# A change to a kernel

A Trainium2 kernel in raw Bass. Each change is traced through the code before it is run; then its result is given, and at the end why.

## The inputs

From the reference program:

~~~python
kernel_name = 'mk_decoder_postln_d1_seqx_r8_3b9038'
~~~

The reference program's inputs, by name, type and shape:

~~~text
x: float32 [4, 256, 256]
itok_BxS_13_99985: int32 [4, 256]
ctx_2048: float32 [4, 256, 256]
L0_attn_Wq: float32 [64, 256]
L0_attn_Wk: float32 [64, 256]
L0_attn_Wv: float32 [256, 256]
L0_attn_Wo: float32 [256, 256]
L0_ffn_Wr: float32 [256, 4]
L0_ffn_br: float32 [4]
L0_ffn_Wg: float32 [4, 256, 1024]
L0_ffn_Wu: float32 [4, 256, 1024]
L0_ffn_Wd: float32 [4, 1024, 256]
~~~

## The kernel

This version passes the check below. Parts that the changes do not touch are left out, as marked.

~~~python
from contextlib import ExitStack
import numpy as np
import concourse.bass as bass
from concourse import mybir
ALU = mybir.AluOpType
ACT = mybir.ActivationFunctionType
AX = mybir.AxisListType
F32 = mybir.dt.float32
F32R = mybir.dt.float32r
BF16 = mybir.dt.bfloat16
I32 = mybir.dt.int32
P = 128
D = 256
DK = D // P
BATCH, SEQ = 4, 256
TOKENS = BATCH * SEQ
CHUNKS = TOKENS // P
RANK = 64
E = 4
VOCAB = 12500
PER_EXPERT = VOCAB // E
F = 1024
NQ = 4
FQ = F // NQ
T = (TOKENS + E * (P - 1)) // P
EPS = 1e-5
FAR = float(1 << 20)
LOG, TOK, ROW = D, D + E, 264
XL = D + E
QKW = DK * 2 * RANK
REGION = TOKENS
BLOCKS2 = E * (REGION // P) + 1
PIECE = 512
GU = DK * 2 * FQ
CHUNK = GU + (FQ // P) * D
SLOTS = 3
CW = E + D + E
EARLY = 3
LATE = T - EARLY
SORTED = BATCH - 1
ROUTED = 7
WHOLE1 = -(-(TOKENS - E * (P - 1)) // P)
BLOCKS = E * CHUNKS
GROUPS = [(0, 3), (3, 5), (5, 7), (7, 9), (9, 11)]
ADDED_BY_PE = (T - 2, T - 1)
GROUP_OF = {t: n for n, (a, b) in enumerate(GROUPS) for t in range(a, b)}
GROUP_ENDING = {b - 1: n for n, (a, b) in enumerate(GROUPS)}
def route_kernel(nc, aw, xT_in, x_in, ids_in, wr_in, br_in, ctx_in, ctxn_in, wffn_in, out):
    scr1 = nc.dram_tensor("x1_sorted", (T * P, ROW), F32).ap()
    scr2 = nc.dram_tensor("x2_sorted", (BLOCKS2 * P, ROW), F32).ap()
    with ExitStack() as ctx:
        def sb(name, shape, dt=F32):
            return ctx.enter_context(nc.sbuf_tensor(name, shape, dt))
        def sem(name):
            return ctx.enter_context(nc.semaphore(name))
# ... lines 56 to 61 left out
        rows = sb("rows", [P, T, ROW])
        buf = sb("buf", [P, T, ROW])
        gate = sb("gate", [P, 2, FQ])
        hid = sb("hid", [P, 2, FQ])
        ones_f = sb("ones_f", [P, P])
        wrc = sb("wrc", [P, DK, E])
        br_all = sb("br_all", [P, E])
        logit = sb("logit", [P, T, E])
        nmr = sb("nmr", [P, 2])
        mv2 = sb("mv2", [P, T, 2])
        ve2 = sb("ve2", [P, T])
        rstd2 = sb("rstd2", [P, T])
        nmr2 = sb("nmr2", [P, T])
        padrow = sb("padrow", [P, ROW])
        ident = sb("ident", [P, P])
        below = sb("below", [P, P], BF16)
        ones = sb("ones", [P, P], BF16)
        ids = sb("ids", [P, CHUNKS], I32)
        wr = sb("wr", [P, DK, E])
        br = sb("br", [1, E])
        one_row = sb("one_row", [1, P])
        tile_no = sb("tile_no", [P, T])
        begins = sb("begins", [P, E, CHUNKS])
        ends = sb("ends", [P, E, CHUNKS])
        expert_of = sb("expert_of", [P, BLOCKS])
        expert_from = sb("expert_from", [P, E - 1])
        tile_no1 = sb("tile_no1", [P, T])
        ones32 = sb("ones32", [P, 3 * BLOCKS])
        prio = sb("prio", [P, E])
        mhalf = sb("mhalf", [P, T])
        idf = sb("idf", [P, CHUNKS])
        ge1 = sb("ge1", [P, E + 1, CHUNKS])
        m1 = sb("m1", [P, CHUNKS, E], BF16)
        m1cum = sb("m1cum", [P, CHUNKS + 1, E], BF16)
        pos1 = sb("pos1", [P, CHUNKS, E])
        key1 = sb("key1", [P, CHUNKS])
        moved = sb("moved", [P, CHUNKS])
        slot1 = sb("slot1", [P, CHUNKS], I32)
        m2 = sb("m2", [P, T, E + 1], BF16)
        base8 = sb("base8", [P, T + 2, E + 1], BF16)
        prio2 = sb("prio2", [P, T, E])
        pos2 = sb("pos2", [P, T, E + 1])
        slot2 = sb("slot2", [P, T], I32)
        valid = sb("valid", [P, T])
        nrs2 = sb("nrs2", [P, T])
        whole = sb("whole", [P, BLOCKS])
        nth = sb("nth", [P, BLOCKS])
        flags = sb("flags", [P, 3, BLOCKS])
        count3 = sb("count3", [P, 3, BLOCKS])
        slot_of = sb("slot_of", [P, BLOCKS])
        shift = sb("shift", [P, BLOCKS + 1])
        step_of = sb("step_of", [P, BLOCKS])
        block_no = sb("block_no", [P, T])
        past = sb("past", [P, T, E - 1])
        expert = sb("expert", [P, T])
        off1 = sb("off1", [P, T], I32)
        off2 = sb("off2", [P, T], I32)
        row2 = sb("row2", [P, T], I32)
        outidx = sb("outidx", [P, T], I32)
        negmax = sb("negmax", [P, 2, 2])
        esum = sb("esum", [P, 2, 2])
        rinv = sb("rinv", [P, 2, 2])
        stats = sb("stats", [P, 2, 6])
        mv = sb("mv", [P, 2, 2, 2])
        rstd = sb("rstd", [P, 2, 2])
        lmax = sb("lmax", [P, T])
        lw = sb("lw", [P, T, E + 1])
        lwmax = sb("lwmax", [P, T])
        lexp = sb("lexp", [P, T, E])
        lsum = sb("lsum", [P, T])
        topw = sb("topw", [P, T])
        reach = rows[:, T - 3, 0:CHUNKS * BLOCKS].rearrange("p (c j) -> p c j", c=CHUNKS)
        has_slot = rows[:, T - 2:T, :].rearrange("p t c -> p (t c)")[:, 0:T * BLOCKS].rearrange("p (t j) -> p t j", t=T)
        cut = [0]
        def carve(n):
            cut[0] += n
            return arena[:, cut[0] - n:cut[0]]
        xT = carve(DK * TOKENS).rearrange("p (k n) -> p k n", k=DK)
        awt = carve(DK * (2 * RANK + 2 * D))
        wqk = awt[:, 0:DK * 2 * RANK].rearrange("p (k n) -> p k n", k=DK)
        wv = awt[:, 256:256 + DK * D].rearrange("p (k n) -> p k n", k=DK)
        woT = awt[:, 768:768 + DK * D].rearrange("p (k n) -> p k n", k=DK)
        wvo = carve(DK * D).rearrange("p (k n) -> p k n", k=DK)
        zt = carve(2 * 2 * D).rearrange("p (b c d) -> p b c d", b=2, c=2)
        at = carve(2 * 2 * SEQ).rearrange("p (b i j) -> p b i j", b=2, i=2)
        aT = carve(2 * 2 * SEQ).rearrange("p (b j i) -> p b j i", b=2, j=2)
        qk = carve(2 * 2 * SEQ).rearrange("p (b w i) -> p b w i", b=2, w=2)[0:RANK]
        acc = arena[:, 0:T * D].rearrange("p (t d) -> p t d", t=T)
        is_slot = arena[:, T * D:T * D + T * BLOCKS].rearrange("p (t j) -> p t j", t=T)
        HALF = E * CHUNK
        CTXN, CTX = E * DK * D, E * DK * CW
        phase2 = w_hi[:, HALF + CTXN:HALF + CTXN + CTX + 4 * D].bitcast(F32)
        ctx_f = phase2[:, 0:CTX]
        ctx4 = ctx_f.rearrange("p (e k n) -> p e k n", e=E, k=DK)
        x1T = [phase2[:, CTX + i * D:CTX + (i + 1) * D] for i in range(2)]
        h1T = [phase2[:, CTX + (2 + i) * D:CTX + (3 + i) * D] for i in range(2)]
        ctxn = w_hi[:, HALF:HALF + CTXN].bitcast(F32).rearrange("p (e k f) -> p e k f", e=E, k=DK)
        def x2s(t, part):
            o = t * 2 * D + part * D
            return xr[:, o:o + D]
        bank = [ctx.enter_context(nc.psum_tensor(f"bank{i}", [P, 512], F32)) for i in range(8)]
        pQK, pZ, pS, pT, pR1, pW = bank[0], bank[1], bank[2:4], bank[4], bank[6], bank[7]
        pO = [bank[5], bank[7]]
        pX, pG, pH, pY = [bank[0], bank[7]], [bank[1], bank[5]], bank[2], [bank[3], bank[4]]
        pR = bank[6][:, 0:(T + 2) * (E + 1)].rearrange("p (t e) -> p t e", e=E + 1)
        pWrSum, pBr, pM = bank[5][:, 0:E], bank[5][:, 8:8 + E], pR1[:, 160:160 + E * DK * E]
        fX = [bank[0], bank[7]]
        fA, fH, fY = [bank[1], bank[5]], [bank[2], bank[6]], [bank[3], bank[4]]
        d_aqk, d_avo, d_xT0, d_xT, d_x, d_ids, d_wr = (
            sem(n) for n in ("d_aqk", "d_avo", "d_xT0", "d_xT", "d_x", "d_ids", "d_wr"))
        d_init1, d_init2 = sem("d_init1"), sem("d_init2")
        d_chunk = [sem(f"d_chunk{i}") for i in range(SLOTS)]
        d_rows = [sem(f"d_rows{t}") for t in range(T)]
        d_scat1, d_scat2, d_out = [sem(f"d_scat1_{i}") for i in range(2)], [sem(f"d_scat2_{i}") for i in range(2)], sem("d_out")
        d_ctx = sem("d_ctx")
        consts = sem("consts")
        pad_ready = sem("pad_ready")
        wvo_done, wvo_copied = sem("wvo_done"), sem("wvo_copied")
        m1_ready, r1_done, route1 = sem("m1_ready"), sem("r1_done"), sem("route1")
        qk_done, z_done, s_done, t_done, o_done = (sem(n) for n in ("qk_done", "z_done", "s_done", "t_done", "o_done"))
        qk_copied, z_copied, exp_done, aT_copied = (sem(n) for n in ("qk_copied", "z_copied", "exp_done", "aT_copied"))
        negmax_ready, o_read = sem("negmax_ready"), sem("o_read")
        var_ready, rstd_ready, row_ready = sem("var_ready"), sem("rstd_ready"), sem("row_ready")
        split_hi, split_lo = sem("split_hi"), sem("split_lo")
        dve_step = sem("dve_step")
        x_done, xhi_done, xlo_done, g_done = (sem(n) for n in ("x_done", "xhi_done", "xlo_done", "g_done"))
        silu_done, h_done, ht_done, hhi_done, hlo_done = (
            sem(n) for n in ("silu_done", "h_done", "ht_done", "hhi_done", "hlo_done"))
        y_done, y_read = sem("y_done"), sem("y_read")
        d_ctxn = sem("d_ctxn")
        br_done, wrc_ready, m_done, router = (
            sem(n) for n in ("br_done", "wrc_ready", "m_done", "router"))
        aggr_ready, x1_copied, h1_copied = sem("aggr_ready"), sem("x1_copied"), sem("h1_copied")
        aggr2_ready, rstd2_ready = sem("aggr2_ready"), sem("rstd2_ready")
        pool_step, valid_step, valid_ready = sem("pool_step"), sem("valid_step"), sem("valid_ready")
        y_evicted = sem("y_evicted")
        nrs_ready, shift2_ready = sem("nrs_ready"), sem("shift2_ready")
        x2_ready, nmr_ready = sem("x2_ready"), sem("nmr_ready")
        mask_ready, r_done, slot_ready = (sem(n) for n in ("mask_ready", "r_done", "slot_ready"))
        tables, row_table = sem("tables"), sem("row_table")
        lexp_done, topw_ready = sem("lexp_done"), sem("topw_ready")
        out_ready = sem("out_ready")
        LN1, LN3 = 0, CHUNKS
        PIECES = CHUNK // PIECE
        def pieces_to(n):
            return n * PIECES
        def piece_list(n):
            got = []
            for i in range(PIECES):
                q, e = divmod(n, E)
                o = ((q % 2) * E + e) * CHUNK + i * PIECE
                got.append((stage[:, n % SLOTS, i * PIECE:(i + 1) * PIECE], w_hi[:, o:o + PIECE], w_lo[:, o:o + PIECE]))
            return got
        all_pieces = [(n, i) + p for n in range(NQ * E) for i, p in enumerate(piece_list(n))]
        Q_PIECES = E * PIECES
        ACT_SPLITS = [2, 1, 3, 2, 2, 2]
        POOL_SPLITS = [4, 0, 0, 0, 8]
        assert sum(ACT_SPLITS) == sum(POOL_SPLITS) == Q_PIECES
        share = [0, 1, 1, 2, 1, 2, 1, 2, 1, 1, 0]
        assert sum(share) == Q_PIECES and len(share) == T
        def quarter_pieces(q, t):
            a = q * Q_PIECES + sum(share[:t])
            return range(a, a + share[t])
        CONSTS = 23
        items = [(q, t) for q in range(NQ) for t in range(T)]
        block = ctx.enter_context(nc.Block())
        @block.sync
        def _(sp):
            xT_rows = xT_in.rearrange("p (k n) -> p k n", k=DK)
            def load_chunk(n):
                if n >= SLOTS:
                    sp.wait_ge(split_lo, pieces_to(n - SLOTS + 1))
                sp.dma_start(stage[:, n % SLOTS, :], wffn_in[n]).then_inc(d_chunk[n % SLOTS], 16)
            sp.dma_start(awt[:, 0:QKW], aw[:, 0:QKW]).then_inc(d_aqk, 16)
            sp.dma_start(xT[:, :, 0:SEQ], xT_rows[:, :, 0:SEQ]).then_inc(d_xT0, 16)
            sp.dma_start(awt[:, QKW:], aw[:, QKW:]).then_inc(d_avo, 16)
            sp.dma_start(xT[:, :, SEQ:], xT_rows[:, :, SEQ:]).then_inc(d_xT, 16)
            load_chunk(0)
            sp.dma_start(buf[:, 0:CHUNKS, 0:D], x_in.rearrange("p (c d) -> p c d", c=CHUNKS)).then_inc(d_x, 16)
            sp.wait_ge(pad_ready, 1)
            sp.dma_start(scr1[WHOLE1 * P:T * P, :].rearrange("(p r) c -> p r c", p=P),
                         padrow[:].unsqueeze(1).broadcast_to([P, T - WHOLE1, ROW])).then_inc(d_init1, 16)
            load_chunk(1)
            sp.dma_start(ctxn, ctxn_in.rearrange("p (e k f) -> p e k f", e=E, k=DK)).then_inc(d_ctxn, 16)
            load_chunk(2)
            sp.dma_start(ctx4[:, :, :, E:E + D], ctx_in.rearrange("p (e k d) -> p e k d", e=E, k=DK)).then_inc(d_ctx, 16)
            load_chunk(3)
            pads2 = scr2.rearrange("(p r) c -> p r c", p=P)
            HALF2 = BLOCKS2 // 2
            sp.dma_start(pads2[:, 0:HALF2, :], padrow[:].unsqueeze(1).broadcast_to([P, HALF2, ROW])).then_inc(d_init2, 16)
            def sorted_rows(t):
                sp.dma_start(rows[:, t, :], scr1[t * P:(t + 1) * P, :]).then_inc(d_rows[t], 16)
            sp.wait_ge(d_scat1[0], 16 * 2 * SORTED)
            for t in range(EARLY):
                sorted_rows(t)
            sp.wait_ge(d_scat1[1], 16 * (CHUNKS - 2 * SORTED))
            for t in range(EARLY, T):
                sorted_rows(t)
            sp.dma_start(pads2[:, HALF2:BLOCKS2, :],
                         padrow[:].unsqueeze(1).broadcast_to([P, BLOCKS2 - HALF2, ROW])).then_inc(d_init2, 16)
            for n in range(E, E + SLOTS):
                load_chunk(n)
            def first_row(t):
                return sp.value_load(row2[0:1, t:t + 1], min_val=0, max_val=(BLOCKS2 - 1) * P)
            def routed_row(t, r):
                sp.dma_start(rows[:, t, :], scr2[bass.ds(r, P), :]).then_inc(d_rows[t], 16)
            sp.wait_ge(row_table, 1)
            r = [first_row(t) for t in range(EARLY)]
            sp.wait_ge(d_scat2[0], 16 * ROUTED)
            for t in range(EARLY):
                routed_row(t, r[t])
            sp.wait_ge(row_table, 2)
            r = {t: first_row(t) for t in range(EARLY, EARLY + 2)}
            sp.wait_ge(d_scat2[1], 16 * (T - ROUTED))
            for t in range(EARLY, T):
                if t not in r:
                    r[t] = first_row(t)
                routed_row(t, r[t])
            for n in range(E + SLOTS, NQ * E):
                load_chunk(n)
            sp.wait_ge(d_out, 16 * T)
        @block.gpsimd
        def _(pool):
            def const(ins):
                ins.then_inc(consts, 1)
                const.n += 1
            const.n = 0
            g = nc.gpsimd
            const(g.memset(padrow[:], 0.0))
            const(g.memset(ident[:], 1.0))
            const(g.memset(below[:], 1.0))
            const(g.memset(ones[:], 1.0))
# ... lines 294 to 318 left out
            g.memset(padrow[:, TOK:TOK + 1], FAR).then_inc(pad_ready, 1)
            const(g.affine_select(out=ident[:], in_=ident[:], compare_op=ALU.is_equal, fill=0.0, base=0,
                                  pattern=[[-1, P]], channel_multiplier=1))
            const(g.affine_select(out=below[:], in_=below[:], compare_op=ALU.is_gt, fill=0.0, base=0,
# ... lines 323 to 326 left out
            def split(k):
                _, _, src, hi, lo = all_pieces[k]
                pool.wait_ge(split_hi, k + 1)
                g.tensor_tensor(out=lo, in0=src, in1=hi.bitcast(F32), op=ALU.subtract).then_inc(split_lo, 1)
            def root(n, buf, i):
                pool.wait_ge(var_ready, n + 1)
                g.tensor_tensor(out=rstd[:, buf, i:i + 1], in0=mv[:, buf, i, 1:2], in1=mhalf[:, 0:1],
                                op=ALU.pow).then_inc(rstd_ready, 1)
            def scatter1(c):
                pool.wait_ge(row_ready, c + 1)
                g.indirect_dma_start(out=scr1, out_offset=bass.IndirectOffsetOnAxis(ap=slot1[:, c:c + 1], axis=0),
                                     in_=buf[:, c, :], in_offset=None, bounds_check=T * P - 1,
                                     oob_is_err=False).then_inc(d_scat1[c // (2 * SORTED)], 16)
# ... lines 340 to 354 left out
            def validity():
                for t in range(T):
                    pool.wait_ge(d_rows[t], 16)
                g.tensor_copy(buf[:, :, TOK], rows[:, :, TOK]).then_inc(valid_step, 1)
                g.tensor_scalar(out=valid[:], in0=rows[:, :, TOK], scalar1=float(TOKENS), scalar2=None,
                                op0=ALU.is_lt).then_inc(valid_step, 1)
                pool.wait_ge(valid_step, 2)
                g.tensor_tensor(out=prio2[:], in0=prio[:].unsqueeze(1).broadcast_to([P, T, E]),
                                in1=valid[:].unsqueeze(2).broadcast_to([P, T, E]), op=ALU.mult).then_inc(valid_ready, 1)
            def root2(n):
                a, b = GROUPS[n]
                pool.wait_ge(aggr2_ready, n + 1)
                g.tensor_scalar(out=ve2[:, a:b], in0=mv2[:, a:b, 1], scalar1=EPS, scalar2=None,
                                op0=ALU.add).then_inc(pool_step, 1)
                pool.wait_ge(pool_step, n + 1)
                g.tensor_tensor(out=rstd2[:, a:b], in0=ve2[:, a:b], in1=mhalf[:, a:b],
                                op=ALU.pow).then_inc(rstd2_ready, 1)
            def scatter2(t):
                pool.wait_ge(slot_ready, GROUP_OF[t] + 1)
                pool.wait_ge(x2_ready, t + 1)
                g.indirect_dma_start(out=scr2, out_offset=bass.IndirectOffsetOnAxis(ap=slot2[:, t:t + 1], axis=0),
                                     in_=buf[:, t, :], in_offset=None, bounds_check=E * REGION - 1,
                                     oob_is_err=False).then_inc(d_scat2[t // ROUTED], 16)
            validity()
            root2(0)
            root2(1)
            pool.wait_ge(d_init2, 32)
            for t in range(0, 3):
                scatter2(t)
            root2(2)
            for t in range(3, ROUTED):
                scatter2(t)
            root2(3)
            root2(4)
            for t in range(ROUTED, T):
                scatter2(t)
            for q in range(NQ):
                for t in range(T):
                    if q < NQ - 1:
                        for k in quarter_pieces(q + 1, t):
                            split(k)
            root(LN3, 0, 0)
            for t in range(T):
                if t + 1 < T:
                    root(LN3 + t + 1, (t + 1) % 2, 0)
                pool.wait_ge(out_ready, t + 1)
                g.indirect_dma_start(out=out, out_offset=bass.IndirectOffsetOnAxis(ap=outidx[:, t:t + 1], axis=0),
                                     in_=buf[:, t, 0:D], in_offset=None, bounds_check=TOKENS - 1,
                                     oob_is_err=False).then_inc(d_out, 16)
        @block.tensor
        def _(pe):
            mm, tr = nc.tensor.matmul, nc.tensor.transpose
            def split_mm(dst, xhi, xlo, whi, wlo, start, stop):
                mm(dst, xhi, whi, start=start, stop=False)
                mm(dst, xhi, wlo, start=False, stop=False)
                return mm(dst, xlo, whi, start=False, stop=stop)
            idle_rhs = ones[:].unsqueeze(1).broadcast_to([P, 4, P])
            def idle_products(n):
                for _ in range(n):
                    mm(bank[2][:, :].rearrange("p (a b) -> p a b", a=4), ones[:], idle_rhs, start=True, stop=True)
            def qk_of(b):
                if b >= 1:
                    pe.wait_ge(qk_copied, 2 * b)
                for k in range(DK):
                    last = mm(pQK[:, 0:SEQ], wqk[:, k, :], xT[:, k, b * SEQ:(b + 1) * SEQ],
                              start=k == 0, stop=k == DK - 1)
                last.then_inc(qk_done, 1)
            pe.wait_ge(consts, CONSTS)
            idle_products(2)
            pe.wait_ge(d_aqk, 16)
            pe.wait_ge(d_xT0, 16)
            qk_of(0)
            pe.wait_ge(d_avo, 16)
            for d in range(DK):
                for k in range(DK):
                    last = mm(pW[:, d * D:(d + 1) * D], wv[:, k, d * P:(d + 1) * P], woT[:, k, :],
                              start=k == 0, stop=k == DK - 1)
            last.then_inc(wvo_done, 1)
            pe.wait_ge(consts, CONSTS)
            pe.wait_ge(m1_ready, CHUNKS)
            R1 = pR1[:, 0:CHUNKS * E]
            mm(R1, below[:], m1[:].rearrange("p c e -> p (c e)"), start=True, stop=False)
            mm(R1, ones[:], m1cum[:, 0:CHUNKS, :].rearrange("p c e -> p (c e)"), start=False, stop=True)
            mm(pR1[:, 64:64 + E], ones[:], m1cum[:, CHUNKS, :], start=True, stop=True)
            mm(pR1[:, 72:72 + E], ones[:], m1cum[:, 2 * SORTED, :], start=True, stop=True).then_inc(r1_done, 1)
            pe.wait_ge(d_wr, 32)
            for k in range(DK):
                mm(pWrSum, ones_f[:], wr[:, k, :], start=k == 0, stop=k == DK - 1)
            mm(pBr, one_row[:], br[:], start=True, stop=True).then_inc(br_done, 1)
            def ctx_router():
                pe.wait_ge(d_ctxn, 16)
                pe.wait_ge(wrc_ready, 1)
                pe.wait_ge(route1, 1)
                for e in range(E):
                    for f in range(DK):
                        o = (e * DK + f) * E
                        for k in range(DK):
                            last = mm(pM[:, o:o + E], ctxn[:, e, k, f * P:(f + 1) * P], wrc[:, k, :],
                                      start=k == 0, stop=k == DK - 1)
                last.then_inc(m_done, 1)
            def z_of(b):
                pe.wait_ge(wvo_copied, 1)
                if b >= 1:
                    pe.wait_ge(z_copied, b)
                for i in range(2):
                    for k in range(DK):
                        o = b * SEQ + i * P
                        last = mm(pZ[:, i * D:(i + 1) * D], xT[:, k, o:o + P], wvo[:, k, :],
                                  start=k == 0, stop=k == DK - 1)
                last.then_inc(z_done, 1)
            def scores(b):
                pe.wait_ge(qk_copied, 2 * (b + 1))
                if b >= 2:
                    pe.wait_ge(exp_done, 2 * (b - 1))
                for i in range(2):
                    last = mm(pS[b % 2][:, i * SEQ:(i + 1) * SEQ], qk[:, b % 2, 0, i * P:(i + 1) * P],
                              qk[:, b % 2, 1, :], start=True, stop=True)
                last.then_inc(s_done, 1)
            def turn(b):
                pe.wait_ge(exp_done, 2 * (b + 1))
                if b >= 1:
                    pe.wait_ge(aT_copied, b)
                for j in range(2):
                    for i in range(2):
                        last = tr(pT[:, j * SEQ + i * P:j * SEQ + (i + 1) * P],
                                  at[:, b % 2, i, j * P:(j + 1) * P], ident[:])
                last.then_inc(t_done, 1)
            def mix(b):
                pe.wait_ge(aT_copied, b + 1)
                pe.wait_ge(z_copied, b + 1)
                pe.wait_ge(wrc_ready, 1)
                for i in range(2):
                    if b >= 1:
                        pe.wait_ge(o_read, 2 * (b - 1) + i + 1)
                    for j in range(2):
                        last = mm(pO[i][:, 0:D], aT[:, b % 2, j, i * P:(i + 1) * P],
                                  zt[:, b % 2, j, :], start=j == 0, stop=j == 1)
                    last.then_inc(o_done, 1)
            z_of(0)
            scores(0)
            pe.wait_ge(d_xT, 16)
            qk_of(1)
            z_of(1)
            scores(1)
            for b in range(BATCH):
                turn(b)
                if b + 2 < BATCH:
                    qk_of(b + 2)
                mix(b)
                if b + 2 < BATCH:
                    z_of(b + 2)
                    scores(b + 2)
            ctx_router()
            offs = {}
            def ctx_off(t):
                offs[t] = pe.value_load(off1[0:1, t:t + 1], min_val=0, max_val=(E - 1) * DK * CW)
                return offs[t]
            def tx(t):
                pe.wait_ge(d_rows[t], 16)
                if t >= 2:
                    pe.wait_ge(x1_copied, t - 1)
                for k in range(DK):
                    last = tr(pX[t % 2][:, k * P:(k + 1) * P], rows[:, t, k * P:(k + 1) * P], ident[:])
                last.then_inc(x_done, 1)
            def up(t):
                off = offs[t]
                pe.wait_ge(x1_copied, t + 1)
                if t >= 2:
                    pe.wait_ge(h_done, t - 1)
                for k in range(DK):
                    last = mm(pG[t % 2][:, 0:E + D], x1T[t % 2][:, k * P:(k + 1) * P], ctx_f[:, bass.ds(off + k * CW, E + D)],
                              start=k == 0, stop=k == DK - 1)
                last.then_inc(g_done, 1)
                if t + 1 < T:
                    ctx_off(t + 1)
            def th(t):
                pe.wait_ge(h_done, t + 1)
                if t >= 1:
                    pe.wait_ge(h1_copied, t)
                for k in range(DK):
                    last = tr(pH[:, k * P:(k + 1) * P], hid[:, t % 2, k * P:(k + 1) * P], ident[:])
                last.then_inc(ht_done, 1)
            def down(t):
                if t >= 2:
                    pe.wait_ge(y_read, t - 1)
                if t in ADDED_BY_PE:
                    pe.wait_ge(silu_done, t + 1)
                    mm(pY[t % 2][:, 0:D + E], ident[:], rows[:, t, 0:XL], start=True, stop=False)
                pe.wait_ge(h1_copied, t + 1)
                off = offs.pop(t)
                for k in range(DK):
                    last = mm(pY[t % 2][:, 0:D + E], h1T[t % 2][:, k * P:(k + 1) * P],
                              ctx_f[:, bass.ds(off + (k * CW + E), D + E)],
                              start=k == 0 and t not in ADDED_BY_PE, stop=k == DK - 1)
                last.then_inc(y_done, 1)
            def rank(n):
                a, b = GROUPS[n]
                pe.wait_ge(mask_ready, n + 1)
                mm(pR[:, a:b, :], below[:], m2[:, a:b, :], start=False, stop=False, skip_group_check=True)
                for s in range(a, b):
                    end = T + 2 if s < ROUTED else T + 1
                    last = mm(pR[:, s + 1:end, :], ones[:], m2[:, s:s + 1, :].broadcast_to([P, end - s - 1, E + 1]),
                              start=False, stop=s == T - 1, skip_group_check=True)
                last.then_inc(r_done, 1)
            pe.wait_ge(d_ctx, 16)
            pe.wait_ge(router, 2)
            pe.wait_ge(tables, 1)
            pe.wait_ge(route1, 1)
            mm(pR[:, :, :], ones[:], base8[:], start=True, stop=False, skip_group_check=True)
            pe.wait_ge(o_read, CHUNKS)
            ctx_off(0)
            idle_products(2)
            tx(0)
            for i in range(T + 2):
                if i + 1 < EARLY or EARLY < i + 1 < T:
                    tx(i + 1)
                if i < T:
                    up(i)
                if i + 1 == EARLY:
                    tx(i + 1)
                if 1 <= i <= T:
                    th(i - 1)
                if i == 7:
                    rank(0)
                if i == 9:
                    rank(1)
                if 2 <= i:
                    down(i - 2)
                if i == 10:
                    rank(2)
            idle_products(8)
            rank(3)
            idle_products(3)
            def ftx(t):
                pe.wait_ge(d_rows[t], 32)
                if t >= 2:
                    pe.wait_ge(xlo_done, t - 1)
                for k in range(DK):
                    last = tr(fX[t % 2][:, k * P:(k + 1) * P], rows[:, t, k * P:(k + 1) * P], ident[:])
                last.then_inc(x_done, 1)
            def w_off(j):
                t = items[j][1]
                offs[j] = pe.value_load(off2[0:1, t:t + 1], min_val=0, max_val=(E - 1) * CHUNK)
                return offs[j]
            def fup(j):
                q, t = items[j]
                off = w_off(j)
                if t == 0:
                    pe.wait_ge(split_lo, (q + 1) * Q_PIECES)
                if q == 0:
                    pe.wait_ge(xlo_done, t + 1)
                if j >= 2:
                    pe.wait_ge(h_done, T + j - 1)
                for k in range(DK):
                    w = bass.ds(off + ((q % 2) * E * CHUNK + k * 2 * FQ), 2 * FQ)
                    last = split_mm(fA[j % 2][:, :], x2s(t, 0)[:, k * P:(k + 1) * P], x2s(t, 1)[:, k * P:(k + 1) * P],
                                    w_hi[:, w], w_lo[:, w], k == 0, k == DK - 1)
                last.then_inc(g_done, 1)
            def fth(j):
                pe.wait_ge(h_done, T + j + 1)
                if j >= 2:
                    pe.wait_ge(hlo_done, j - 1)
                for k in range(FQ // P):
                    last = tr(fH[j % 2][:, k * P:(k + 1) * P], hid[:, (T + j) % 2, k * P:(k + 1) * P], ident[:])
                last.then_inc(ht_done, 1)
            def fdown(j):
                q, t = items[j]
                pe.wait_ge(hlo_done, j + 1)
                if j >= 2:
                    pe.wait_ge(y_read, T + j - 1)
                b = j % 2
                off = offs.pop(j)
                for k in range(FQ // P):
                    w = bass.ds(off + ((q % 2) * E * CHUNK + GU + k * D), D)
                    last = split_mm(fY[j % 2][:, 0:D], hT[:, b, 0, k * P:(k + 1) * P], hT[:, b, 1, k * P:(k + 1) * P],
                                    w_hi[:, w], w_lo[:, w], k == 0, k == FQ // P - 1)
                last.then_inc(y_done, 1)
            pe.wait_ge(tables, 2)
            ftx(0)
            rank(4)
            for i in range(len(items) + 2):
                if i == EARLY:
                    fth(i - 1)
                    fdown(i - 2)
                    pe.wait_ge(tables, 3)
                    ftx(i)
                    ftx(i + 1)
                    fup(i)
                else:
                    if i + 1 < T and i + 1 != EARLY:
                        ftx(i + 1)
                    if i < len(items):
                        fup(i)
                    if 1 <= i <= len(items):
                        fth(i - 1)
                    if i >= 2:
                        fdown(i - 2)
        @block.scalar
        def _(act):
            a = nc.scalar.activation
            act.dma_start(ids[:], ids_in).then_inc(d_ids, 16)
            act.dma_start(wr[:], wr_in.rearrange("p (k n) -> p k n", k=DK)).then_inc(d_wr, 16)
            act.dma_start(br[:], br_in).then_inc(d_wr, 16)
            def copy_qk(b):
                act.wait_ge(qk_done, b + 1)
                if b >= 2:
                    act.wait_ge(s_done, b - 1)
                for w in range(2):
                    a(qk[:, b % 2, w, :], pQK[w * RANK:(w + 1) * RANK, 0:SEQ], ACT.Copy).then_inc(qk_copied, 1)
            def copy_z(b):
                act.wait_ge(z_done, b + 1)
                if b >= 2:
                    act.wait_ge(o_done, 2 * (b - 1))
                a(zt[:, b % 2, :, :].rearrange("p c d -> p (c d)"), pZ[:, :], ACT.Copy).then_inc(z_copied, 1)
            def exps(b):
                act.wait_ge(negmax_ready, b + 1)
                if b >= 2:
                    act.wait_ge(t_done, b - 1)
                for i in range(2):
                    a(at[:, b % 2, i, :], pS[b % 2][:, i * SEQ:(i + 1) * SEQ], ACT.Exp, bias=negmax[:, b % 2, i:i + 1],
                      accum_out=esum[:, b % 2, i:i + 1]).then_inc(exp_done, 1)
            def split(k):
                n, _, src, hi, _ = all_pieces[k]
                act.wait_ge(d_chunk[n % SLOTS], 16 * (n // SLOTS + 1))
                if n >= E:
                    act.wait_ge(y_done, T + (n // E - 1) * T)
                a(hi, src, ACT.Copy).then_inc(split_hi, 1)
            act.wait_ge(consts, CONSTS)
            a(gate[:, 0, 0:1], ones_f[:, 0:1], ACT.Exp)
            done = [0]
            def splits(n):
                for _ in range(n):
                    split(done[0])
                    done[0] += 1
            copy_qk(0)
            copy_z(0)
            splits(ACT_SPLITS[0])
            copy_qk(1)
            exps(0)
            copy_z(1)
            splits(ACT_SPLITS[1])
            for b in range(BATCH):
                act.wait_ge(t_done, b + 1)
                if b >= 2:
                    act.wait_ge(o_done, 2 * (b - 1))
                a(aT[:, b % 2, :, :].rearrange("p j i -> p (j i)"), pT[:, :], ACT.Copy).then_inc(aT_copied, 1)
                if b + 1 < BATCH:
                    exps(b + 1)
                if b + 2 < BATCH:
                    copy_qk(b + 2)
                splits(ACT_SPLITS[2 + b])
                if b + 2 < BATCH:
                    copy_z(b + 2)
            assert done[0] == Q_PIECES
            a(gate[:, 0, 0:1], ones_f[:, 0:1], ACT.Silu)
            act.wait_ge(wrc_ready, 1)
            a(ctx4[:, :, :, 0:E], wrc[:].unsqueeze(1).broadcast_to([P, E, DK, E]), ACT.Copy).then_inc(router, 1)
            act.wait_ge(m_done, 1)
            a(ctx4[:, :, :, E + D:CW], pM.rearrange("p (e k n) -> p e k n", e=E, k=DK), ACT.Copy).then_inc(router, 1)
            def x1copy(t):
                act.wait_ge(x_done, t + 1)
                if t >= 2:
                    act.wait_ge(g_done, t - 1)
                a(x1T[t % 2], pX[t % 2][:, 0:D], ACT.Copy).then_inc(x1_copied, 1)
            def silu(t):
                act.wait_ge(g_done, t + 1)
                if t >= 2:
                    act.wait_ge(h_done, t - 1)
                a(rows[:, t, LOG:LOG + E], pG[t % 2][:, 0:E], ACT.Copy)
                a(gate[:, t % 2, :], pG[t % 2][:, E:E + D], ACT.Silu).then_inc(silu_done, 1)
            def h1copy(t):
                act.wait_ge(ht_done, t + 1)
                if t >= 2:
                    act.wait_ge(y_done, t - 1)
                a(h1T[t % 2], pH[:, 0:D], ACT.Copy).then_inc(h1_copied, 1)
            def norm2(t):
                act.wait_ge(shift2_ready, t + 1)
                a(buf[:, t, 0:D], buf[:, t, 0:D], ACT.Identity, bias=nmr2[:, t:t + 1],
                  scale=rstd2[:, t:t + 1]).then_inc(x2_ready, 1)
            def shift2(n):
                s, e = GROUPS[n]
                act.wait_ge(rstd2_ready, n + 1)
                a(nrs2[:, s:e], rstd2[:, s:e], ACT.Copy, scale=-1.0).then_inc(nrs_ready, 1)
                act.wait_ge(nrs_ready, n + 1)
                for t in range(s, e):
                    a(nmr2[:, t:t + 1], mv2[:, t, 0:1], ACT.Identity, scale=nrs2[:, t:t + 1]).then_inc(shift2_ready, 1)
            def evict(t):
                act.wait_ge(y_done, t + 1)
                a(buf[:, t, 0:XL], pY[t % 2][:, 0:XL], ACT.Copy).then_inc(y_evicted, 1)
            SHIFT_AT = {6: 0, 9: 1, 10: 2}
            NORMS_AT = {7: (0, 1), 8: (2,), 9: (3, 4), 10: (5, 6)}
            x1copy(0)
            for i in range(T + 1):
                if i + 1 < EARLY or EARLY < i + 1 < T:
                    x1copy(i + 1)
                if i < T:
                    silu(i)
                if i + 1 == EARLY:
                    x1copy(i + 1)
                if 1 <= i:
                    h1copy(i - 1)
                if i in SHIFT_AT:
                    shift2(SHIFT_AT[i])
                for t in NORMS_AT.get(i, ()):
                    norm2(t)
            for t in ADDED_BY_PE:
                evict(t)
            for n in range(GROUP_OF[ROUTED], len(GROUPS)):
                shift2(n)
                for t in range(*GROUPS[n]):
                    norm2(t)
            def fxhi(t):
                act.wait_ge(x_done, T + t + 1)
                a(x2s(t, 0), fX[t % 2][:, 0:D], ACT.Copy).then_inc(xhi_done, 1)
            def fsilu(j):
                act.wait_ge(g_done, T + j + 1)
                act.wait_ge(h_done, T + j - 1)
                a(gate[:, (T + j) % 2, :], fA[j % 2][:, 0:FQ], ACT.Silu).then_inc(silu_done, 1)
            def fhhi(j):
                act.wait_ge(ht_done, T + j + 1)
                act.wait_ge(y_done, T + j - 1)
                a(hT[:, j % 2, 0, :], fH[j % 2][:, 0:FQ], ACT.Copy).then_inc(hhi_done, 1)
            def norm_row(t):
                act.wait_ge(nmr_ready, t + 1)
                a(buf[:, t, 0:D], buf[:, t, 0:D], ACT.Identity, bias=nmr[:, t % 2:t % 2 + 1],
                  scale=rstd[:, t % 2, 0:1]).then_inc(out_ready, 1)
            fxhi(0)
            for i in range(len(items) + 4):
                if i == EARLY:
                    fhhi(i - 1)
                    fxhi(i)
                    fxhi(i + 1)
                    fsilu(i)
                else:
                    if i + 1 < T and i + 1 != EARLY:
                        fxhi(i + 1)
                    if i < len(items):
                        fsilu(i)
                    if 1 <= i <= len(items):
                        fhhi(i - 1)
                t = i - 4 - (len(items) - T)
                if t >= 0:
                    norm_row(t)
                if i < len(items):
                    q, t = items[i]
# ... lines 800 to 805 left out
        def _(dve):
            v = nc.vector
            steps = [0]
            def step(ins):
                steps[0] += 1
                ins.then_inc(dve_step, 1)
                dve.wait_ge(dve_step, steps[0])
            def per_block(counts):
                return counts.unsqueeze(2).broadcast_to([P, E, CHUNKS])
            def by_expert(row):
                return row.rearrange("p (e c) -> p e c", e=E)
            def running(out, flags):
                step(v.tensor_tensor_scan(out=out, data0=ones32[:, 0:flags.shape[1]], data1=flags, initial=0.0,
                                          op0=ALU.mult, op1=ALU.add))
            def early_flags(counts):
                step(v.tensor_tensor(out=by_expert(whole[:]), in0=per_block(counts), in1=ends[:], op=ALU.is_ge))
                running(nth[:], whole[:])
            def early_chosen():
                step(v.scalar_tensor_tensor(out=flags[:, 0, :], in0=nth[:], scalar=float(EARLY), in1=whole[:],
                                            op0=ALU.is_le, op1=ALU.mult))
# ... lines 826 to 844 left out
            v.tensor_copy(br_all[:], pBr)
            v.scalar_tensor_tensor(out=wrc[:], in0=pWrSum.unsqueeze(1).broadcast_to([P, DK, E]), scalar=-1.0 / D,
                                   in1=wr[:], op0=ALU.mult, op1=ALU.add).then_inc(wrc_ready, 1)
            def maxes(b):
                dve.wait_ge(s_done, b + 1)
                v.tensor_reduce(out=negmax[:, b % 2, :], in_=pS[b % 2][:, :].rearrange("p (i j) -> p i j", i=2),
                                axis=AX.X, op=ALU.max, negate=True).then_inc(negmax_ready, 1)
# ... lines 852 to 885 left out
            def inverse_sums(b):
                dve.wait_ge(exp_done, 2 * (b + 1))
                step(v.reciprocal(rinv[:, b % 2, :], esum[:, b % 2, :]))
            def variance_eps(buf, i):
                return v.scalar_tensor_tensor(out=mv[:, buf, i, 1:2], in0=mv[:, buf, i, 1:2], scalar=EPS,
                                              in1=ones_f[:, 0:1], op0=ALU.add, op1=ALU.mult)
            def row_moments(b, i):
                c = 2 * b + i
                row = buf[:, c, 0:D]
                dve.wait_ge(o_done, c + 1)
                v.scalar_tensor_tensor(out=row, in0=pO[i][:, 0:D], scalar=rinv[:, b % 2, i:i + 1],
                                       in1=row, op0=ALU.mult, op1=ALU.add).then_inc(o_read, 1)
                dve.wait_ge(o_read, c + 1)
                step(v.bn_stats(stats[:, i, :], row))
                step(v.bn_aggr(mv[:, b % 2, i, :], stats[:, i, :]))
                variance_eps(b % 2, i).then_inc(var_ready, 1)
            def row_norm(b, i):
                dve.wait_ge(rstd_ready, LN1 + 2 * b + i + 1)
                row = buf[:, 2 * b + i, 0:D]
                v.scalar_tensor_tensor(out=row, in0=row, scalar=mv[:, b % 2, i, 0:1],
                                       in1=rstd[:, b % 2, i:i + 1].broadcast_to([P, D]),
                                       op0=ALU.subtract, op1=ALU.mult).then_inc(row_ready, 1)
# ... lines 908 to 916 left out
            def hidden(t):
                dve.wait_ge(silu_done, t + 1)
                if t >= 2:
                    dve.wait_ge(ht_done, t - 1)
                v.tensor_tensor(out=hid[:, t % 2, :], in0=pG[t % 2][:, E:E + D], in1=gate[:, t % 2, :],
                                op=ALU.mult).then_inc(h_done, 1)
# ... lines 923 to 956 left out
            def place(n):
                a, b = GROUPS[n]
                dve.wait_ge(mask_ready, n + 1)
                dve.wait_ge(r_done, n + 1)
                step(v.tensor_tensor(out=pos2[:, a:b, :], in0=pR[:, a:b, :], in1=m2[:, a:b, :], op=ALU.mult))
                with nc.allow_low_precision(reason="row numbers below 2^21, exact in the sum's fp32"):
                    v.tensor_reduce(out=slot2[:, a:b], in_=pos2[:, a:b, :], axis=AX.X, op=ALU.add).then_inc(slot_ready, 1)
            def row_tables(a, b):
                w = b - a
                step(v.tensor_tensor(out=is_slot[:, a:b, :], in0=nth[:].unsqueeze(1).broadcast_to([P, w, BLOCKS]),
                                     in1=tile_no[:, 0:w].unsqueeze(2).broadcast_to([P, w, BLOCKS]), op=ALU.is_le))
                step(v.tensor_reduce(out=block_no[:, a:b], in_=is_slot[:, a:b, :], axis=AX.X, op=ALU.add))
                v.scalar_tensor_tensor(out=row2[:, a:b], in0=block_no[:, a:b], scalar=float(P), in1=ones_f[:, 0:w],
                                       op0=ALU.mult, op1=ALU.mult).then_inc(row_table, 1)
                step(v.tensor_tensor(out=past[:, a:b, :], in0=block_no[:, a:b].unsqueeze(2).broadcast_to([P, w, E - 1]),
                                     in1=expert_from[:].unsqueeze(1).broadcast_to([P, w, E - 1]), op=ALU.is_ge))
                step(v.tensor_reduce(out=expert[:, a:b], in_=past[:, a:b, :], axis=AX.X, op=ALU.add))
                v.scalar_tensor_tensor(out=off2[:, a:b], in0=expert[:, a:b], scalar=float(CHUNK), in1=ones_f[:, 0:w],
                                       op0=ALU.mult, op1=ALU.mult).then_inc(tables, 1)
            def early_tables():
                dve.wait_ge(r_done, GROUP_OF[ROUTED - 1] + 1)
                early_flags(pR[:, T + 1, 0:E])
                row_tables(0, EARLY)
                early_chosen()
            def late_tables():
                step(v.tensor_tensor(out=by_expert(whole[:]), in0=per_block(pR[:, T, 0:E]), in1=begins[:], op=ALU.is_gt))
                step(v.tensor_tensor(out=whole[:], in0=whole[:], in1=flags[:, 0, :], op=ALU.subtract))
                running(nth[:], whole[:])
                row_tables(EARLY, T)
            def fxlo(t):
                dve.wait_ge(xhi_done, t + 1)
                v.tensor_tensor(out=x2s(t, 1), in0=fX[t % 2][:, 0:D], in1=x2s(t, 0).bitcast(F32),
                                op=ALU.subtract).then_inc(xlo_done, 1)
# ... lines 990 to 1018 left out
            def fhidden(j):
                dve.wait_ge(silu_done, T + j + 1)
                dve.wait_ge(ht_done, T + j - 1)
                v.tensor_tensor(out=hid[:, (T + j) % 2, :], in0=fA[j % 2][:, FQ:2 * FQ], in1=gate[:, (T + j) % 2, :],
                                op=ALU.mult).then_inc(h_done, 1)
            def fhlo(j):
                dve.wait_ge(hhi_done, j + 1)
                v.tensor_tensor(out=hT[:, j % 2, 1, :], in0=fH[j % 2][:, 0:FQ],
                                in1=hT[:, j % 2, 0, :].bitcast(F32), op=ALU.subtract).then_inc(hlo_done, 1)
            def fsum(j):
                q, t = items[j]
                dve.wait_ge(y_done, T + j + 1)
                if q == 0:
                    v.tensor_copy(acc[:, t, :], fY[j % 2][:, 0:D]).then_inc(y_read, 1)
                elif q < NQ - 1:
                    v.tensor_tensor(out=acc[:, t, :], in0=fY[j % 2][:, 0:D], in1=acc[:, t, :],
                                    op=ALU.add).then_inc(y_read, 1)
                if q == NQ - 2:
                    dve.wait_ge(y_read, T + j + 1)
                    step(v.scalar_tensor_tensor(out=acc[:, t, :], in0=acc[:, t, :], scalar=topw[:, t:t + 1],
                                                in1=rows[:, t, 0:D], op0=ALU.mult, op1=ALU.add))
            def gates():
                dve.wait_ge(lexp_done, 1)
                step(v.reduce_sum(lsum[:], lexp[:], AX.X))
                step(v.reciprocal(topw[:], lsum[:]))
                step(v.tensor_copy(outidx[:], rows[:, :, TOK]))
            def finish(t):
                dve.wait_ge(y_done, T + len(items) - T + t + 1)
                r = buf[:, t, 0:D]
                v.scalar_tensor_tensor(out=r, in0=fY[(len(items) - T + t) % 2][:, 0:D], scalar=topw[:, t:t + 1],
                                       in1=acc[:, t, :], op0=ALU.mult, op1=ALU.add).then_inc(y_read, 1)
                dve.wait_ge(y_read, len(items) + t + 1)
                step(v.bn_stats(stats[:, t % 2, :], r))
                step(v.bn_aggr(mv[:, t % 2, 0, :], stats[:, t % 2, :]))
                variance_eps(t % 2, 0).then_inc(var_ready, 1)
            def finish_norm(t):
                dve.wait_ge(rstd_ready, LN3 + t + 1)
                if t >= 2:
                    dve.wait_ge(out_ready, t - 1)
                v.scalar_tensor_tensor(out=nmr[:, t % 2:t % 2 + 1], in0=mv[:, t % 2, 0, 0:1], scalar=-1.0,
                                       in1=rstd[:, t % 2, 0:1], op0=ALU.mult, op1=ALU.mult).then_inc(nmr_ready, 1)
# ... lines 1060 to 1080 left out
def kernel(**inputs):
    import concourse.bacc as bacc
    from concourse.bass_utils import run_bass_kernel_spmd
    def rows_first(a, k):
        n = a.shape[-1]
        return np.ascontiguousarray(a.reshape(k, P, n).transpose(1, 0, 2).reshape(P, k * n))
# ... lines 1087 to 1111 left out
    args = [nc.dram_tensor(n, a.shape, mybir.dt.from_np(a.dtype), kind="ExternalInput").ap() for n, a in arrays.items()]
    out = nc.dram_tensor("out_tokens", (TOKENS, D), F32, kind="ExternalOutput").ap()
# ... lines 1114 to 1117 left out
~~~

## The check

Each version is built for the chip and then run in the instruction-level simulator with its race detector on. The run must end, and the outputs must be finite and agree with the reference within bounds. A version can fail by a data race, a semaphore race, a deadlock, NaN or inf, wrong values, a read of memory that it has not written, or a refusal by the build. The simulator fills memory that was never written with NaN and refuses most reads of bytes that still belong to an earlier tile.

## Change 1, to the kernel above

~~~diff
--- before.py
+++ after.py
@@ -146,6 +146,7 @@
         at = carve(2 * 2 * SEQ).rearrange("p (b i j) -> p b i j", b=2, i=2)
         aT = carve(2 * 2 * SEQ).rearrange("p (b j i) -> p b j i", b=2, j=2)
         qk = carve(2 * 2 * SEQ).rearrange("p (b w i) -> p b w i", b=2, w=2)[0:RANK]
+        mT = qk[0:E].rearrange("p b w i -> p b (w i)")
         acc = arena[:, 0:T * D].rearrange("p (t d) -> p t d", t=T)
         is_slot = arena[:, T * D:T * D + T * BLOCKS].rearrange("p (t j) -> p t j", t=T)
         HALF = E * CHUNK
@@ -165,6 +166,7 @@
         pX, pG, pH, pY = [bank[0], bank[7]], [bank[1], bank[5]], bank[2], [bank[3], bank[4]]
         pR = bank[6][:, 0:(T + 2) * (E + 1)].rearrange("p (t e) -> p t e", e=E + 1)
         pWrSum, pBr, pM = bank[5][:, 0:E], bank[5][:, 8:8 + E], pR1[:, 160:160 + E * DK * E]
+        pMT = [bank[0][0:E, :], bank[1][0:E, :]]
         fX = [bank[0], bank[7]]
         fA, fH, fY = [bank[1], bank[5]], [bank[2], bank[6]], [bank[3], bank[4]]
         d_aqk, d_avo, d_xT0, d_xT, d_x, d_ids, d_wr = (
@@ -191,6 +193,7 @@
         d_ctxn = sem("d_ctxn")
         br_done, wrc_ready, m_done, router = (
             sem(n) for n in ("br_done", "wrc_ready", "m_done", "router"))
+        mT_done, mT_copied = sem("mT_done"), sem("mT_copied")
         aggr_ready, x1_copied, h1_copied = sem("aggr_ready"), sem("x1_copied"), sem("h1_copied")
         aggr2_ready, rstd2_ready = sem("aggr2_ready"), sem("rstd2_ready")
         pool_step, valid_step, valid_ready = sem("pool_step"), sem("valid_step"), sem("valid_ready")
@@ -445,12 +448,18 @@
                 pe.wait_ge(d_ctxn, 16)
                 pe.wait_ge(wrc_ready, 1)
                 pe.wait_ge(route1, 1)
-                for e in range(E):
-                    for f in range(DK):
-                        o = (e * DK + f) * E
-                        for k in range(DK):
-                            last = mm(pM[:, o:o + E], ctxn[:, e, k, f * P:(f + 1) * P], wrc[:, k, :],
-                                      start=k == 0, stop=k == DK - 1)
+                for h in range(E // 2):
+                    for k in range(DK):
+                        last = mm(pMT[h].rearrange("p (e f) -> p e f", e=2), wrc[:, k, :], ctxn[:, 2 * h:2 * h + 2, k, :],
+                                  start=k == 0, stop=k == DK - 1)
+                    last.then_inc(mT_done, 1)
+                for h in range(E // 2):
+                    pe.wait_ge(mT_copied, h + 1)
+                    for c in range(2 * DK):
+                        o = (h * 2 * DK + c) * E
+                        last = tr(pM[:, o:o + E], mT[:, h, c * P:(c + 1) * P], ident[0:E, 0:E])
+                    if h == 0:
+                        idle_products(4)
                 last.then_inc(m_done, 1)
             def z_of(b):
                 pe.wait_ge(wvo_copied, 1)
@@ -556,14 +565,14 @@
                     last = mm(pR[:, s + 1:end, :], ones[:], m2[:, s:s + 1, :].broadcast_to([P, end - s - 1, E + 1]),
                               start=False, stop=s == T - 1, skip_group_check=True)
                 last.then_inc(r_done, 1)
-            pe.wait_ge(d_ctx, 16)
-            pe.wait_ge(router, 2)
             pe.wait_ge(tables, 1)
             pe.wait_ge(route1, 1)
             mm(pR[:, :, :], ones[:], base8[:], start=True, stop=False, skip_group_check=True)
             pe.wait_ge(o_read, CHUNKS)
             ctx_off(0)
-            idle_products(2)
+            idle_products(5)
+            pe.wait_ge(d_ctx, 16)
+            pe.wait_ge(router, 2)
             tx(0)
             for i in range(T + 2):
                 if i + 1 < EARLY or EARLY < i + 1 < T:
@@ -582,9 +591,9 @@
                     down(i - 2)
                 if i == 10:
                     rank(2)
-            idle_products(8)
+            idle_products(12)
             rank(3)
-            idle_products(3)
+            idle_products(6)
             def ftx(t):
                 pe.wait_ge(d_rows[t], 32)
                 if t >= 2:
@@ -643,6 +652,8 @@
                 else:
                     if i + 1 < T and i + 1 != EARLY:
                         ftx(i + 1)
+                    if i == 0:
+                        idle_products(3)
                     if i < len(items):
                         fup(i)
                     if 1 <= i <= len(items):
@@ -709,6 +720,9 @@
             a(gate[:, 0, 0:1], ones_f[:, 0:1], ACT.Silu)
             act.wait_ge(wrc_ready, 1)
             a(ctx4[:, :, :, 0:E], wrc[:].unsqueeze(1).broadcast_to([P, E, DK, E]), ACT.Copy).then_inc(router, 1)
+            for h in range(E // 2):
+                act.wait_ge(mT_done, h + 1)
+                a(mT[:, h, :], pMT[h], ACT.Copy).then_inc(mT_copied, 1)
             act.wait_ge(m_done, 1)
             a(ctx4[:, :, :, E + D:CW], pM.rearrange("p (e k n) -> p e k n", e=E, k=DK), ACT.Copy).then_inc(router, 1)
             def x1copy(t):
~~~

### Trace

1. The hunks in order:
   - `mT = qk[0:E]...` is a [4, 2, 512] view of the `qk` bytes.
   - `pMT` is partitions 0 to 3 of banks 0 and 1, 512 columns each.
   - Semaphores `mT_done` and `mT_copied` are new.
   - `ctx_router` now makes the product with `wrc` stationary, then transposes it from `mT` into `pM` (bank 6, columns 160 to 191). Four idle products go to bank 2.
   - The waits on `d_ctx` and `router` move below the `pR` product and `ctx_off(0)`; the idle count there goes from 2 to 5.
   - Idle counts 8 and 3 become 12 and 6, and three more are added at i == 0 of the last loop.
   - The scalar engine gains two copies `pMT[h]` to `mT[:, h, :]` ahead of its `m_done` wait.

2. Shapes and values. `wrc[:, k, :]` is [128, 4] stationary and `ctxn[:, 2*h:2*h+2, k, :]` is [128, 2, 256] moving, so the output is 4 partitions by 512 fp32. That is one whole bank, the limit the Trainium skill states on its PSUM page. The sum over k starts at k 0 and stops at k 1. The result at [e', (e, f)] is the sum of `wrc[k, e'] * ctxn[e, k, f]`, the transpose of the old block. For h=0 the transposes use o = 0, 4, 8, 12; for h=1, o = 16, 20, 24, 28. The old o = (e*2+f)*4 gives the same eight values with c = (e mod 2)*2 + f. `tr` takes [4, 128] with a 4 by 4 identity and yields [128, 4]. The values agree, and all operands are fp32.

3. Who last used `qk`? `mT` covers partitions 0 to 3 of all its 1024 columns. The last readers are the products of `scores(3)`, issued on the PE before `ctx_router`. The scalar copy waits `mT_done`, raised by later matmuls, and PE matmuls complete in program order. The arena offsets are xT 2048, awt 3328, wvo 3840, zt 4864, at 5888, aT 6912, qk 7936. `acc` and `is_slot` end at 2816 + 352 = 3168, below 6912. No overlap arises there.

4. Banks 0 and 1 before `pMT`. Bank 0 was last read by `copy_qk(3)`; `scores(3)` waits `qk_copied` at 8, its final value. Bank 1 was last read by `copy_z(3)`; `mix(3)` waits `z_copied` at 4. Both waits precede `ctx_router` on the PE, so the new writes are ordered after those reads.

5. Banks 0 and 1 after `pMT`. `tx(0)` writes bank 0 and `up(0)` bank 1. The scalar reads of `pMT` raise `mT_copied`, and `pe.wait_ge(mT_copied, h + 1)` is reached for h=0 and h=1 before the last transposes. Both banks are free by then.

6. Could the handshake hang? PE issues both halves and raises `mT_done` to 1 and 2 without waiting on a copy. The scalar engine copies twice, raising `mT_copied` to 1 and 2; PE then transposes and raises `m_done`; the scalar engine copies `pM` and raises `router` to 2. `last` after the loop is the transpose at h=1, c=3, since `idle_products` has its own scope. No cycle appears. The moved waits gate nothing that `tables` or `route1` visibly needs from PE beyond what was issued.

7. Idle products to bank 2. In `ctx_router`, bank 2 was last used by `scores(2)`; `turn(2)` waits `exp_done` at 6, and each exp follows the maximum through `negmax_ready`. After the main loop, `down(10)` waits `h1_copied` at 11, so `pH` has been read. At i == 0 of the last loop, `fth(0)` has not yet written bank 2. All are ordered.

8. The moved waits. Before the change the sequence was `router` at 2, then `tables`, `route1`, then `mm(pR[:, :, :], ones[:], base8[:], start=True, ...)`. `pR` is bank 6, columns 0 to 64, all 128 partitions. `router` at 2 was raised by the scalar copy `a(ctx4[:, :, :, E + D:CW], pM...)`, a read of bank 6, columns 160 to 191, all partitions. After the change that product waits only `tables` at 1 and `route1` at 1.

9. Does another wait order the two? `route1` was already passed inside `ctx_router`, before the transposes. `tables` at 1 is raised in a left-out vector line (the later values 2 and 3 come from `row_tables`); no printed vector line waits on `m_done` or `router`. `o_read` is waited at `CHUNKS` only below the product, and stands for vector reads of banks 5 and 7. So PE issues the write to bank 6 directly behind the last transpose, while the scalar engine, released by `m_done` from that same transpose, reads bank 6.

10. Do disjoint columns excuse it? The bytes do not overlap, and the start clears bits rather than the data in `pM`, so the values survive at the byte level. The Trainium skill's PSUM page says two engines on one bank and one 32-partition quadrant at once collide even at disjoint columns, a TensorE write against a ScalarE read included. It asks for semaphores by bank and quadrant. All four quadrants are shared here.

11. Does the remaining code keep that discipline? `ctx_router` itself waits `route1` before `pM`, though the routing results lie at columns 0 to 75 and `pM` at 160 and above; that wait separates two users of bank 6. `rank(3)` against the vector reads in `place(2)` could show whether unordered disjoint columns are tolerated, but the calls that order the masks are left out, so that question stays open.

12. Other moved pieces. `ctx_off(0)` reads `off1` after `tables`, so it needs no `router`. `tx(0)` and `up(0)` still follow `d_ctx` and `router`, so `ctx4` is complete before its first read. The later `rank` products accumulate on bits set by the base product, which still follows every `pM` write on the PE queue.

13. Weighing: the arithmetic, the aliasing of `qk`, the banks of `pMT` and the handshake close. What remains is the `pR` product in bank 6, unordered with the scalar read of `pM` in the same bank and quadrants once `pe.wait_ge(router, 2)` sits below it. The forecast is a race reported as a PSUM bank conflict. The doubt is whether disjoint columns count; if they do not, the version would pass.

Verdict before the run: it fails with a data race (chance of passing: 40 in 100).

### Result

The version failed with a data race.

~~~text
PsumBankConflict: PSUM bank conflict (core 0): Activation READ(bank6) and the earlier PE WRITE(bank6) both use PSUM bank 6, partitions 0-31, and nothing orders them: the earlier instruction is PE instruction #94 and engine Activation is only synchronized with PE instructions through #93.
Prior Instruction I-745 :  PE Matmult wait:S[route1]>=1 out=[dt.float32@bank6_set:[[512, 128], [1, 65]]] in=[dt.bfloat16@base8_set:[[65, 128], [1, 65]], dt.bfloat16@ones_set:[[128, 128], [1, 128]]] start_tensor_calc=True stop_tensor_calc=False tile_size=(128, 128) tile_position=(0, 0) 
Current Instruction I-4068 : ACT Activation wait:S[m_done]>=1 out=[dt.float32@w_hi_set+8452:[[12288, 128], [264, 8], [1, 4]]] in=[dt.float32@bank6_set+160:[[512, 128], [1, 32]], 0, 1, 0] func=ActivationFunctionType.Copy  update:S[router]++1
~~~

## Trying a fix

Steps 8 to 10 found this: Activation I-4068, the `pM` copy, is synchronized only through PE #93, while PE #94, I-745, is the `pR` product in bank 6 that waits `route1` alone. The product needs `router` at 2 before it; `d_ctx` can stay below.

~~~diff
--- before.py
+++ after.py
@@ -568,4 +568,5 @@
             pe.wait_ge(tables, 1)
             pe.wait_ge(route1, 1)
+            pe.wait_ge(router, 2)
             mm(pR[:, :, :], ones[:], base8[:], start=True, stop=False, skip_group_check=True)
             pe.wait_ge(o_read, CHUNKS)
@@ -573,5 +574,4 @@
             idle_products(5)
             pe.wait_ge(d_ctx, 16)
-            pe.wait_ge(router, 2)
             tx(0)
             for i in range(T + 2):
~~~

The copy of `pM` raises `router` to 2 when it completes, so the `pR` write now follows that read. The copy needs only `m_done`, already issued, so no new cycle arises. `ctx4` still has both its waits before `up(0)`. The transposed product, the handshake and the idle products in bank 2 trace cleanly. The remaining risk is a second fault that the first one hid, perhaps through left-out lines; it looks small. Chance of passing: 92 in 100.

The patched version passed the check.

The pass confirms that the wait on `router` orders the pair in bank 6; the patched version was not run on a chip. It cures the fault, giving up the product's start ahead of the `pM` copy. The cause's "waits `route1` alone" is false: `pe.wait_ge(tables, 1)` also precedes it.

## Why change 1 failed

The rule, in the message and on the Trainium skill's PSUM page, keeps engines apart by bank and 32-partition quadrant, so disjoint columns do not excuse a pair. Before the change `pe.wait_ge(router, 2)` stood above the product, and the scalar read itself raises the second count. A chip is exposed too: that page reports a collision error and mostly wrong reads when such accesses overlap in time. Whether they overlap here was not run.

The trace in hindsight. The forecast was right, by the real cause. Steps 8 to 10 decided it, and they hold.

Step 9 leans on left-out lines for where `tables` first rises, so "directly behind the last transpose" holds only if `tables` is already 1 by then (`route1` was waited for inside `ctx_router`); the message shows that neither wait orders the pair. The doubt in step 13, "whether disjoint columns count", is settled for the checker: they do.

The patched version passes with the new `pMT` products, `mT` copies and idle products kept, so the closings of steps 3 to 7 met no objection from the simulator. The question about `rank(3)` and `place(2)` in step 11 concerns code that the passing version keeps.

To carry over. When a wait is moved below a matmul, check which other engine's read or write that wait stood for, and compare PSUM users by bank and 32-partition quadrant rather than by columns.
